# A change to a kernel

A Trainium2 kernel in raw Bass. Each change is traced through the code before it is run; then its result is given, and at the end why.

## The inputs

From the reference program:

~~~python
kernel_name = 'mk_gnn_resnorm_d4_gnn_r32_2a44a5'
~~~

The reference program's inputs, by name, type and shape:

~~~text
x: float32 [3125, 128]
src: int32 [53125]
dst: int32 [53125]
edge_type_8: int32 [53125]
L0_gnn_message_W: float32 [8, 128, 128]
L0_gnn_message_b: float32 [8, 128]
L0_gnn_gru_w_ih: float32 [384, 128]
L0_gnn_gru_w_hh: float32 [384, 128]
L0_gnn_gru_b_ih: float32 [384]
L0_gnn_gru_b_hh: float32 [384]
L1_gnn_W1: float32 [128, 128]
L1_gnn_b1: float32 [128]
L1_gnn_W2: float32 [128, 128]
L1_gnn_b2: float32 [128]
L1_gnn_c1_Wl: float32 [128, 128]
L1_gnn_c1_bl: float32 [128]
L1_gnn_c1_Wr: float32 [128, 128]
L1_gnn_c2_Wl: float32 [128, 128]
L1_gnn_c2_bl: float32 [128]
L1_gnn_c2_Wr: float32 [128, 128]
L2_gnn_weight: float32 [8, 128, 128]
L2_gnn_self_loop_weight: float32 [128, 128]
L2_gnn_bias: float32 [128]
L3_gnn_W: float32 [128, 128]
L3_gnn_att: float32 [4, 64]
L3_gnn_bias: float32 [128]
~~~

## The kernel

This version passes the check below. Parts that the changes do not touch are left out, as marked.

~~~python
import concourse.bass as bass
from concourse import mybir
from concourse.alu_op_type import AluOpType as ALU
from contextlib import ExitStack
F32 = mybir.dt.float32
BF16 = mybir.dt.bfloat16
I32 = mybir.dt.int32
ACT = mybir.ActivationFunctionType
AX = mybir.AxisListType
ds = bass.ds
P = 128
NODES, EDGES, FEAT, TYPES = 3125, 53125, 128, 8
HEADS, HEAD_F = 4, 32
TILES = -(-NODES // P)
PADN = TILES * P
FULL = NODES // P
# ... lines 17 to 32 stand in the diff
AW = 132
TROW = FEAT + HEADS + 6
FAR = 2.0 ** 100
EPS = 1e-5
# ... lines 37 to 62 stand in the diff
        def sb(name, shape, dt=F32):
            return ctx.enter_context(nc.sbuf_tensor(name, shape, dt))
        def sem(name):
            return ctx.enter_context(nc.semaphore(name))
        typed_table = nc.dram_tensor("typed_table", (PADN * TYPES, FEAT), F32, kind="Internal").ap()
        node_table = nc.dram_tensor("node_table", (PADN, FEAT), F32, kind="Internal").ap()
# ... lines 69 to 75 stand in the diff
        hT = sb("hT", [P, PADN])
        rows = sb("rows", [P, TILES * TROW])
        acc = sb("acc", [P, (TILES + 1) * AW])
        work = sb("work", [P, GROUP * TYPES * FEAT])
        typed_out = work[:, :].rearrange("p (j n) -> p j n", j=GROUP)
# ... lines 81 to 92 left out
        identf = sb("identf", [P, P])
# ... lines 94 to 100 left out
        lane = sb("lane", [P, P])
        laneb = sb("laneb", [P, P], BF16)
# ... lines 103 to 113 left out
        e_zero = sb("e_zero", [P, PER])
        rowtot = sb("rowtot", [P, TILES + 1])
        bk = sb("bk", [P, 12, TILES + 1])
        bki = sb("bki", [P, 4, TILES + 1], I32)
        bad = sb("bad", [P, 2])
# ... lines 119 to 136 stand in the diff
        ohm = sb("ohm", [P, SLOTS, HALVES, P], BF16)
        ohT = sb("ohT", [P, SLOTS, HALVES, P])
        aT = sb("aT", [12, SLOTS, HALVES, P], BF16)
        cm = sb("cm", [P, SLOTS, 12])
        lg = sb("lg", [P, SLOTS, 3, HALVES, HEADS])
# ... lines 142 to 151 left out
        den = sb("den", [P, TILES, HEADS])
        spl = sb("spl", [P, 2, TILES, HEADS])
        loaded_x, loaded_w, loaded_e = sem("loaded_x"), sem("loaded_w"), sem("loaded_e")
        pool_seq, const_ready = sem("pool_seq"), sem("const_ready")
        dve_seq, dve_pace = sem("dve_seq"), sem("dve_pace")
        code_ready, order_known = sem("code_ready"), sem("order_known")
        bucket_sums, bucket_base, bad_sum = sem("bucket_sums"), sem("bucket_base"), sem("bad_sum")
# ... lines 159 to 165 stand in the diff
        pace = sem("pace")
        typed_done = [sem(f"typed_done{k}") for k in range(2)]
        typed_evac = [sem(f"typed_evac{k}") for k in range(2)]
        typed_written = [[sem(f"typed_written{k}_{j}") for j in range(GROUP)] for k in range(2)]
        table_written = {k: sem(f"table_written{k}") for k in (1, 2, 4,)}
        arrived = [sem(f"arrived{b}") for b in range(SLOTS)]
        ix_ready = sem("ix_ready")
        oh_ready = sem("oh_ready")
        product = sem("product")
        acc_done = sem("acc_done")
# ... lines 176 to 189 left out
        std_ready = [sem(f"std_ready{k}") for k in range(5)]
        x_ready = [sem(f"x_ready{k}") for k in range(5)]
        x_again = {k: sem(f"x_again{k}") for k in (0, 2, 3,)}
        x_T = {k: sem(f"x_T{k}") for k in (0, 2, 3,)}
        gat_rows, gat_state = sem("gat_rows"), sem("gat_state")
        turned, turned_sb, masked, seg_max = sem("turned"), sem("turned_sb"), sem("masked"), sem("seg_max")
        spread, logits, weights, weighted = sem("spread"), sem("logits"), sem("weights"), sem("weighted")
        out_rows, out_written = sem("out_rows"), sem("out_written")
        block = ctx.enter_context(nc.Block())
# ... lines 199 to 201 left out
        def region(r, width=GW):
            return PS[:, 1024 * r:1024 * r + width]
        def bank(b, n=512, p=P):
            return PS[0:p, 512 * b:512 * b + n]
# ... lines 206 to 247 left out
        def _(pool):
            steps = [0]
            def link(ins):
                steps[0] += 1
                ins.then_inc(pool_seq, 1)
                pool.wait_ge(pool_seq, steps[0])
# ... lines 254 to 263 left out
            link(pool.affine_select(out=ident4[:, :, :], in_=ident4[:, :, :], compare_op=ALU.not_equal, fill=FAR,
                                    base=0, pattern=[[0, HEADS], [-1, P]], channel_multiplier=1))
            link(pool.memset(onesf[:, :], 1.0))
            link(pool.affine_select(out=below[:, :], in_=onesf[:, :], compare_op=ALU.is_gt, fill=0.0,
                                    base=0, pattern=[[1, P]], channel_multiplier=-1))
            link(pool.memset(headsel[:, :, :], 1.0))
            link(pool.affine_select(out=headsel[:, :, :], in_=headsel[:, :, :], compare_op=ALU.is_ge, fill=0.0,
                                    base=0, pattern=[[-3, HEADS], [0, P]], channel_multiplier=1))
            link(pool.affine_select(out=headsel[:, :, :], in_=headsel[:, :, :], compare_op=ALU.is_ge, fill=0.0,
                                    base=2, pattern=[[3, HEADS], [0, P]], channel_multiplier=-1))
# ... lines 274 to 280 stand in the diff
            pool.wait_ge(code_ready, 1)
            pool.wait_ge(order_known, 1)
            disorder = pool.value_load(flag[0:1, 0:1], min_val=0, max_val=1)
            with pool.If(disorder > 0):
                pool.wait_ge(place_ready, 1)
                with pool.Fori(0, PER) as t:
# ... lines 287 to 291 left out
                    pool.indirect_dma_start(list_code, bass.IndirectOffsetOnAxis(ap=scat[:, 0:1], axis=0),
                                            scat[:, 1:2], None).then_inc(scattered, 16)
                    pool.indirect_dma_start(list_dst, bass.IndirectOffsetOnAxis(ap=scat[:, 0:1], axis=0),
                                            scat[:, 2:3], None).then_inc(scattered, 16)
                    pool.wait_ge(scattered, t * 32 + 32)
                    pool.sem_inc(pace, 1)
            with pool.Else():
                pool.dma_start(list_code.rearrange("(p t) a -> p (t a)", t=PER), e_code[:, :]).then_inc(scattered, 16)
# ... lines 300 to 332 stand in the diff
                act.dma_start(wraw[:, n, :], w).then_inc(loaded_w, 16)
# ... lines 334 to 355 left out
            def typed(k):
                def unit(i, j, half, first):
                    u = 2 * j + half
                    act.wait_ge(typed_done[k], i * (2 * GROUP) + u + 1)
                    if not first and half == 0:
                        act.wait_ge(typed_written[k][j], i * 16)
                    act.activation(typed_out[:, j, 512 * half:512 * half + 512], bank(u % 5), ACT.Copy).then_inc(typed_evac[k], 1)
                for j in range(GROUP):
                    for half in range(2):
                        unit(0, j, half, True)
                with act.Fori(1, GROUPS) as i:
                    for j in range(GROUP):
# ... lines 368 to 388 stand in the diff
                act.wait_ge(gates_done, i * 4 + 1)
# ... lines 390 to 395 left out
                act.wait_ge(x_again[0], i + 1)
# ... lines 397 to 403 stand in the diff
                act.wait_ge(linear_done[1], i + 1)
# ... lines 405 to 411 stand in the diff
                act.wait_ge(linear_done[2], i + 1)
                act.activation(cT[:, :], region(1), ACT.Relu, bias=bcol[:, B_C2:B_C2 + 1]).then_inc(hidden_T[2], 1)
                norm(2, i)
# ... lines 415 to 421 stand in the diff
                norm(3, i)
                act.wait_ge(x_again[3], i + 1)
                act.activation(xT[:, ds(i * GW, GW)], region(2), ACT.Copy).then_inc(x_T[3], 1)
            def beat(at):
                w = at(LEAD + LAG_EXP)
                if w.within():
                    act.wait_ge(logits, w.count())
                    act.activation(rescale[:, w.slot, :], dm[:, w.slot, :], ACT.Exp)
                    act.activation(wm[:, w.slot, :, :, HEAD_F], wd[:, w.slot, :, :], ACT.Exp).then_inc(weights, 1)
                u = at(0)
# ... lines 432 to 438 stand in the diff
                    act.activation(oh[:, o.slot, :, :], ohm[:, o.slot, :, :], ACT.Copy, bias=1.0).then_inc(oh_float, 1)
                t = at(LEAD + LAG_TURN)
                if t.within():
# ... lines 442 to 448 stand in the diff
        def _(pe):
            def turn_group(r, source, i):
                for j in range(GROUP):
                    last = pe.transpose(PS[:, 1024 * r + j * P:1024 * r + (j + 1) * P],
                                        source(i, j), identf[:, :])
# ... lines 454 to 483 left out
            def typed(k, w):
                def unit(i, j, half, first):
# ... lines 486 to 490 left out
                    if k == 0:
                        last = pe.matmul(bank(u % 5), onesb[:, :], L0b_parts[:, 512 * half:512 * half + 512], start=False, stop=True)
                    last.then_inc(typed_done[k], 1)
# ... lines 494 to 499 left out
            pe.wait_ge(xT_ready, GROUPS)
# ... lines 501 to 528 stand in the diff
                linear(1, [(wT[:, IH, :], whole(mT)), (wT[:, HH, :], of(xT, i))]).then_inc(gates_done, 1)
# ... lines 530 to 538 left out
                pe.wait_ge(hidden_T[0], i + 1)
# ... lines 540 to 546 stand in the diff
                pe.wait_ge(agg_T[1], i + 1)
# ... lines 548 to 550 left out
                pe.wait_ge(hidden2_T[1], i + 1)
# ... lines 552 to 558 stand in the diff
                pe.wait_ge(agg_T[2], i + 1)
# ... lines 560 to 564 left out
                pe.wait_ge(x_T[2], i + 1)
# ... lines 566 to 572 stand in the diff
                    last = pe.matmul(PS[:, j * P:(j + 1) * P], acc[:, ds(i * (GROUP * AW) + j * AW, P)], identf[:, :],
                                     start=False, stop=True)
                last.then_inc(linear_done[3], 1)
# ... lines 576 to 580 left out
                WA = FEAT + 2 * HEADS
# ... lines 582 to 586 left out
            def beat(at):
# ... lines 588 to 606 left out
                if m.within():
# ... lines 608 to 610 left out
                    for half in range(HALVES):
                        b = 1 + 2 * (m.slot % 2) + half
                        pe.matmul(bank(b), ohm[:, m.slot, half, :], ident4[:, :, :].rearrange("p h e -> p (h e)"), start=True, stop=True)
                        for h in range(HEADS):
                            last = pe.matmul(PS[:, 512 * b + h * P:512 * b + (h + 1) * P], headsel[:, h, :], aT[:, m.slot, half, :],
                                             start=False, stop=True, skip_group_check=True)
                    last.then_inc(masked, 1)
                t = at(LAG_TURN)
                if t.within():
# ... lines 620 to 633 stand in the diff
            def link(ins):
                steps[0] += 1
                ins.then_inc(dve_seq, 1)
                dve.wait_ge(dve_seq, steps[0])
# ... lines 638 to 660 left out
            for b in range(TILES + 1):
                link(dve.tensor_scalar(e_f[:, :], e_g[:, :], float(b), None, ALU.is_equal))
                ins = dve.tensor_reduce(rowtot[:, b:b + 1], e_f[:, :], AX.X, ALU.add)
                if b < TILES:
                    link(ins)
            ins.then_inc(rowtot_ready, 1)
# ... lines 667 to 672 stand in the diff
            link(dve.tensor_tensor_scan(bk[:, END, :], bk[:, CNT, :], bk[:, ZERO, :], 0.0, ALU.add, ALU.add))
            link(dve.tensor_tensor(bk[:, START, :], bk[:, END, :], bk[:, CNT, :], ALU.subtract))
            link(dve.tensor_tensor(base[:, :], bank(7, TILES + 1), bk[:, START, :], ALU.add))
# ... lines 676 to 707 stand in the diff
                dve.memset(e_zero[:, :], 0.0).then_inc(sort_seq, 1)
                dve.wait_ge(sort_seq, 2)
                with dve.Fori(0, TILES + 1) as b:
                    dve.tensor_scalar(e_f[:, :], e_g[:, :], lane[:, ds(b, 1)], None, ALU.is_equal).then_inc(sort_seq, 1)
                    dve.wait_ge(sort_seq, b * 4 + 3)
                    dve.tensor_tensor_scan(e_cum[:, :], e_f[:, :], e_zero[:, :], 0.0, ALU.add, ALU.add).then_inc(sort_seq, 1)
                    dve.wait_ge(sort_seq, b * 4 + 4)
                    dve.scalar_tensor_tensor(out=e_cum[:, :], in0=e_cum[:, :], scalar=base[:, ds(b, 1)], in1=e_f[:, :],
                                             op0=ALU.add, op1=ALU.mult).then_inc(sort_seq, 1)
                    dve.wait_ge(sort_seq, b * 4 + 5)
                    dve.tensor_tensor(e_pos[:, :], e_pos[:, :], e_cum[:, :], ALU.add).then_inc(sort_seq, 1)
                    dve.wait_ge(sort_seq, b * 4 + 6)
                dve.memset(bad[:, 1:2], 0.0).then_inc(place_ready, 1)
            with dve.Else():
                dve.memset(bad[:, 1:2], 0.0).then_inc(place_ready, 1)
# ... lines 723 to 752 stand in the diff
                def beat(at):
                    now, add = at(0), at(3)
                    if now.within():
                        one_hot(k, now)
                    if add.within():
                        tile = tile_of(add)
                        dve.wait_ge(product, add.count(0, k))
                        if add.after(1):
# ... lines 761 to 767 stand in the diff
                def begin(self, i):
                    self.i, self.n = i, 0
                def __call__(self, ins):
                    self.n += 1
                    ins.then_inc(self.s, 1)
# ... lines 773 to 775 left out
            def norm(k, i, seq, source, target):
# ... lines 777 to 780 left out
                for j in range(GROUP):
                    ins = dve.bn_aggr(mv[:, j, :], stats[:, j, :])
                ins.then_inc(var_ready[k], 1)
                dve.wait_ge(std_ready[k], i + 1)
                seq(dve.reciprocal(rs[:, :], sd[:, :]))
                for j in range(GROUP):
                    ins = dve.tensor_scalar(target(i, j), source(j), mv[:, j, 0:1], rs[:, j:j + 1], ALU.subtract, ALU.mult)
                return ins
# ... lines 789 to 795 stand in the diff
            seq = Seq(sem("dve_gru"), 6)
            with dve.Fori(0, GROUPS) as i:
                seq.begin(i)
                cols = ds(i * GW, GW)
# ... lines 800 to 812 left out
                norm(0, i, seq, lambda j: PS[:, 1024 + j * P:1024 + (j + 1) * P], new_x).then_inc(x_ready[0], 1)
                dve.wait_ge(rows_turned_back[0], i + 1)
                dve.tensor_copy(rows[:, cols], region(0)).then_inc(rows_ready[0], 1)
                seq.end()
            def mean(k, i):
                dve.tensor_tensor(mn[:, :].rearrange("p (j d) -> p j d", d=P),
                                  acc[:, ds(i * (GROUP * AW), GROUP * AW)].rearrange("p (j a) -> p j a", a=AW)[:, :, 0:P],
# ... lines 820 to 832 stand in the diff
                mean(2, i)
                dve.wait_ge(hidden_T[2], i + 1)
                dve.tensor_tensor(u1[:, :], xT[:, ds(i * GW, GW)], cT[:, :], ALU.add).then_inc(y_T[2], 1)
                dve.wait_ge(y_turned[2], i + 1)
# ... lines 837 to 843 stand in the diff
                seq.begin(i)
                dve.wait_ge(hidden_T[3], i + 1)
                dve.tensor_tensor(u1[:, :], xT[:, ds(i * GW, GW)], cT[:, :], ALU.add).then_inc(y_T[3], 1)
                dve.wait_ge(y_turned[3], i + 1)
                norm(3, i, seq, lambda j: PS[:, 1024 + j * P:1024 + (j + 1) * P], new_x).then_inc(x_ready[3], 1)
                dve.wait_ge(rows_turned_back[3], i + 1)
                WA = FEAT + 2 * HEADS
# ... lines 851 to 876 left out
            def beat(at):
# ... lines 878 to 926 left out
                if do_m:
                    dve.wait_ge(max_step, m.n * 5 + 5)
                    dve.tensor_scalar(here[:, 4:8], bm[:, s, 4:8], 1.0, None, ALU.mult).then_inc(max_kept, 1)
                if do_a:
                    dve.wait_ge(rescaled, a.count())
                    dve.wait_ge(product, a.count(0, 4))
                    dve.tensor_tensor(sums_here, sums_here, bank(6 + a.slot % 2, AW), ALU.add).then_inc(acc_done, 1)
                if do_w:
                    dve.wait_ge(weights, w.count())
# ... lines 936 to 943 stand in the diff
            seq = Seq(sem("dve_out"), 5)
            with dve.Fori(0, GROUPS) as i:
                seq.begin(i)
                here = acc[:, ds(i * (GROUP * AW), GROUP * AW)].rearrange("p (q f) -> p q f", f=HEAD_F + 1)
# ... lines 948 to 976 left out
~~~

## The check

Each version is built for the chip and then run in the instruction-level simulator with its race detector on. The run must end, and the outputs must be finite and agree with the reference within bounds. A version can fail by a data race, a semaphore race, a deadlock, NaN or inf, wrong values, a read of memory that it has not written, or a refusal by the build. The simulator fills memory that was never written with NaN and refuses most reads of bytes that still belong to an earlier tile.

## Change 1, to the kernel above

~~~diff
--- before.py
+++ after.py
@@ -17,16 +17,11 @@
 LASTN = NODES - FULL * P
 HALVES = 2
 UNIT = HALVES * P
-ROWS = -(-EDGES // UNIT)
-PADE = ROWS * UNIT
+PADE = -(-EDGES // UNIT) * UNIT
 PER = PADE // P
 LASTP = EDGES - (P - 1) * PER
-UNITS = ROWS + TILES - 1
-UJ = 2
-UQ = UNITS // UJ
-P_BITS, UNIT_BITS, TYPE_BITS = P.bit_length() - 1, UNIT.bit_length() - 1, TYPES.bit_length() - 1
+P_BITS, TYPE_BITS = P.bit_length() - 1, TYPES.bit_length() - 1
 SLOTS = 8
-TURNS = UNITS // SLOTS
 GROUP = 5
 GROUPS = TILES // GROUP
 GW = GROUP * P
@@ -37,26 +32,40 @@
 LAG_TURN, LAG_MASK, LAG_MAX, LAG_SPREAD, LAG_LOGIT, LAG_EXP, LAG_WEIGHT, LAG_SUM, LAG_ADD = 0, 1, 2, 3, 3, 4, 4, 5, 6
 LAG_LAST = 6
 LEAD = 3
-assert UQ * UJ == UNITS and TURNS * SLOTS == UNITS and GROUPS * GROUP == TILES and 0 < LASTP <= PER
+class Cut:
+    def __init__(self, halves, uj):
+        self.halves, self.edges = halves, halves * P
+        self.bits = self.edges.bit_length() - 1
+        self.rows = PADE // self.edges
+        self.units = self.rows + TILES - 1
+        self.turns = self.units // SLOTS
+        self.uj, self.uq = uj, self.units // uj
+        assert self.uq * uj == self.units and self.uq <= P and self.turns * SLOTS == self.units
+CHUNKS = Cut(1, 4)
+PAIRS = Cut(HALVES, 2)
+assert GROUPS * GROUP == TILES and 0 < LASTP <= PER
 class Unit:
-    def __init__(self, turn, at):
+    def __init__(self, cut, turn, at):
+        self.cut = cut
         self.n = turn * SLOTS + at
         self.slot = at % SLOTS
         self.round = turn + at // SLOTS
     def count(self, more=0, k=0):
-        return self.n + (1 + more + k * UNITS)
+        return self.n + (1 + more + k * CHUNKS.units)
+    def gathered(self, k):
+        return self.round * (16 * self.cut.halves) + (self.cut.halves + k * CHUNKS.turns) * 16
     def within(self):
-        return not isinstance(self.n, int) or 0 <= self.n < UNITS
+        return not isinstance(self.n, int) or 0 <= self.n < self.cut.units
     def after(self, n):
         return not isinstance(self.n, int) or self.n >= n
-def over_units(eng, step, lag):
+def over_units(eng, cut, step, lag):
     for b in range(SLOTS):
-        step(lambda delay: Unit(0, b - delay))
-    with eng.Fori(1, TURNS) as turn:
+        step(lambda delay: Unit(cut, 0, b - delay))
+    with eng.Fori(1, cut.turns) as turn:
         for b in range(SLOTS):
-            step(lambda delay: Unit(turn, b - delay))
+            step(lambda delay: Unit(cut, turn, b - delay))
     for b in range(lag):
-        step(lambda delay: Unit(TURNS, b - delay))
+        step(lambda delay: Unit(cut, cut.turns, b - delay))
 def build(nc, x, src, dst, etype, L0W, L0b, w_ih, w_hh, b_ih, b_hh, W1, b1, W2, b2, c1l, c1b, c1r,
           c2l, c2b, c2r, L2W, L2S, L2b, L3W, L3a, L3b, out):
     with ExitStack() as ctx:
@@ -69,7 +78,7 @@
         gat_table = nc.dram_tensor("gat_table", (PADN, TROW), F32, kind="Internal").ap()
         list_code = nc.dram_tensor("list_code", (PADE, 1), I32, kind="Internal").ap()
         list_dst = nc.dram_tensor("list_dst", (PADE, 1), I32, kind="Internal").ap()
-        unit_tiles = nc.dram_tensor("unit_tiles", (UNITS, 1), I32, kind="Internal").ap()
+        unit_tiles = {cut: nc.dram_tensor(f"unit_tiles{cut.halves}", (cut.units, 1), I32, kind="Internal").ap() for cut in (CHUNKS, PAIRS)}
         PS = ctx.enter_context(nc.psum_tensor("PS", [P, 8 * 512], F32))
         xn = sb("xn", [P, PADN])
         xT = sb("xT", [P, PADN])
@@ -119,18 +128,20 @@
         flag = sb("flag", [P, 1], I32)
         base = sb("base", [P, TILES + 1])
         scat = sb("scat", [P, 3], I32)
-        pr = sb("pr", [UQ, 6, UJ])
-        prc = sb("prc", [UQ, UJ, TILES])
-        prd = sb("prd", [UQ, UJ, TILES])
-        unit_no = sb("unit_no", [UQ, UJ], I32)
-        unit_row = sb("unit_row", [UQ, UJ], I32)
-        unit_tile = sb("unit_tile", [UQ, UJ], I32)
-        got_i = sb("got_i", [UQ, 2 * UJ, UNIT], I32)
-        got_f = sb("got_f", [UQ, 2 * UJ, UNIT])
-        chunk_code = sb("chunk_code", [P, HALVES, UNITS], I32)
-        chunk_src = sb("chunk_src", [P, HALVES, UNITS], I32)
-        chunk_dst = sb("chunk_dst", [P, HALVES, UNITS])
-        tile_at = sb("tile_at", [1, UNITS], I32)
+        def of_cut(name, shape, dt=F32):
+            return {cut: sb(f"{name}{cut.halves}", shape(cut), dt) for cut in (CHUNKS, PAIRS)}
+        pr = of_cut("pr", lambda c: [c.uq, 3, c.uj])
+        prc = of_cut("prc", lambda c: [c.uq, c.uj, TILES])
+        prd = of_cut("prd", lambda c: [c.uq, c.uj, TILES])
+        unit_no = of_cut("unit_no", lambda c: [c.uq, c.uj], I32)
+        unit_row = of_cut("unit_row", lambda c: [c.uq, c.uj], I32)
+        unit_tile = of_cut("unit_tile", lambda c: [c.uq, c.uj], I32)
+        got_i = of_cut("got_i", lambda c: [c.uq, 2 * c.uj, c.edges], I32)
+        got_f = of_cut("got_f", lambda c: [c.uq, 2 * c.uj, c.edges])
+        unit_code = sb("unit_code", [P, 1, CHUNKS.units], I32)
+        unit_src = of_cut("unit_src", lambda c: [P, c.halves, c.units], I32)
+        unit_dst = of_cut("unit_dst", lambda c: [P, c.halves, c.units])
+        tile_at = of_cut("tile_at", lambda c: [1, c.units], I32)
         ix = sb("ix", [P, SLOTS, HALVES], I32)
         g = sb("g", [P, SLOTS, HALVES, TROW])
         oh = sb("oh", [P, SLOTS, HALVES, P])
@@ -159,7 +170,7 @@
         rowtot_ready, bad_ready = sem("rowtot_ready"), sem("bad_ready")
         place_ready, scattered, list_ready = sem("place_ready"), sem("scattered"), sem("list_ready")
         units_ready, unit_dma = sem("units_ready"), sem("unit_dma")
-        rows_got, rows_float, rows_turned, chunks_ready = sem("rows_got"), sem("rows_float"), sem("rows_turned"), sem("chunks_ready")
+        rows_got, rows_float, rows_turned, lists_ready = sem("rows_got"), sem("rows_float"), sem("rows_turned"), sem("lists_ready")
         weights_turned, weights_ready, att_zeroed = sem("weights_turned"), sem("weights_ready"), sem("att_zeroed")
         tiles_loaded, sort_seq, bias_split, oh_float = sem("tiles_loaded"), sem("sort_seq"), sem("bias_split"), sem("oh_float")
         x_padded, x_turned, xT_ready = sem("x_padded"), sem("x_turned"), sem("xT_ready")
@@ -274,7 +285,8 @@
             link(pool.iota(lane_i[:, :], pattern=[[1, P]], base=0, channel_multiplier=0))
             link(pool.tensor_copy(lane[:, :], lane_i[:, :]))
             link(pool.tensor_copy(laneb[:, :], lane_i[:, :]))
-            link(pool.iota(unit_no[:, :], pattern=[[UQ, UJ]], base=0, channel_multiplier=1))
+            for cut in (CHUNKS, PAIRS):
+                link(pool.iota(unit_no[cut][:, :], pattern=[[cut.uq, cut.uj]], base=0, channel_multiplier=1))
             link(pool.memset(epst[:, :], EPS))
             link(pool.memset(onesb[:, :], 1.0))
             pool.memset(g[:, :, :, :], 1.0).then_inc(const_ready, 1)
@@ -300,33 +312,37 @@
                 pool.dma_start(list_dst.rearrange("(p t) a -> p (t a)", t=PER), e_dst[:, :]).then_inc(scattered, 16)
                 pool.wait_ge(scattered, 32)
                 pool.sem_inc(pace, 1)
-            pool.wait_ge(units_ready, 1)
-            code_rows = list_code.rearrange("(r e) a -> r (e a)", e=UNIT)
-            dst_rows = list_dst.rearrange("(r e) a -> r (e a)", e=UNIT)
-            for j in range(UJ):
-                where = bass.IndirectOffsetOnAxis(ap=unit_row[:, j:j + 1], axis=0)
-                pool.indirect_dma_start(got_i[:, j, :], None, code_rows, where).then_inc(rows_got, 16)
-                pool.indirect_dma_start(got_i[:, UJ + j, :], None, dst_rows, where).then_inc(rows_got, 16)
-            pool.dma_start(unit_tiles.rearrange("(j p) a -> p (j a)", p=UQ), unit_tile[:, :], allow_slow_non_contiguous=True).then_inc(unit_dma, 16)
-            pool.wait_ge(unit_dma, 16)
-            pool.dma_start(tile_at[:, :], unit_tiles.rearrange("n a -> a n")).then_inc(tiles_loaded, 16)
-            def gathers(k, table, width, written, total):
+            for at, cut in enumerate((CHUNKS, PAIRS)):
+                pool.wait_ge(units_ready, at + 1)
+                pool.sem_inc(pace, 1)
+                code_rows = list_code.rearrange("(r e) a -> r (e a)", e=cut.edges)
+                dst_rows = list_dst.rearrange("(r e) a -> r (e a)", e=cut.edges)
+                for j in range(cut.uj):
+                    where = bass.IndirectOffsetOnAxis(ap=unit_row[cut][:, j:j + 1], axis=0)
+                    pool.indirect_dma_start(got_i[cut][:, j, :], None, code_rows, where).then_inc(rows_got, 16)
+                    pool.indirect_dma_start(got_i[cut][:, cut.uj + j, :], None, dst_rows, where).then_inc(rows_got, 16)
+                pool.dma_start(unit_tiles[cut].rearrange("(j p) a -> p (j a)", p=cut.uq), unit_tile[cut][:, :],
+                               allow_slow_non_contiguous=True).then_inc(unit_dma, 16)
+            pool.wait_ge(unit_dma, 32)
+            for cut in (CHUNKS, PAIRS):
+                pool.dma_start(tile_at[cut][:, :], unit_tiles[cut].rearrange("n a -> a n")).then_inc(tiles_loaded, 16)
+            def gathers(k, cut, table, width, written, total):
                 for s in written:
                     pool.wait_ge(s, total)
                 def beat(u):
                     u = u(0)
                     pool.wait_ge(ix_ready, u.count(0, k))
                     pool.sem_inc(pace, 1)
-                    for half in range(HALVES):
+                    for half in range(cut.halves):
                         pool.indirect_dma_start(g[:, u.slot, half, 0:width], None, table,
                                                 bass.IndirectOffsetOnAxis(ap=ix[:, u.slot, half:half + 1], axis=0))\
                             .then_inc(arrived[u.slot], 16)
-                over_units(pool, beat, 0)
-            gathers(0, typed_table, FEAT, typed_written[0], 16 * GROUPS)
-            gathers(1, node_table, FEAT, [table_written[1]], 16 * GROUPS)
-            gathers(2, node_table, FEAT, [table_written[2]], 16 * GROUPS)
-            gathers(3, typed_table, FEAT, typed_written[1], 16 * GROUPS)
-            gathers(4, gat_table, TROW, [table_written[4]], 16)
+                over_units(pool, cut, beat, 0)
+            gathers(0, CHUNKS, typed_table, FEAT, typed_written[0], 16 * GROUPS)
+            gathers(1, CHUNKS, node_table, FEAT, [table_written[1]], 16 * GROUPS)
+            gathers(2, CHUNKS, node_table, FEAT, [table_written[2]], 16 * GROUPS)
+            gathers(3, CHUNKS, typed_table, FEAT, typed_written[1], 16 * GROUPS)
+            gathers(4, PAIRS, gat_table, TROW, [table_written[4]], 16)
         @block.scalar
         def _(act):
             for n, w in ((W1i, W1), (W2i, W2), (C1L, c1l), (C1R, c1r), (C2L, c2l), (C2R, c2r), (L3i, L3W)):
@@ -368,21 +384,23 @@
                         for half in range(2):
                             unit(i, j, half, False)
             typed(0)
-            act.wait_ge(rows_turned, 1)
-            act.activation(chunk_code[:, :, :].rearrange("p a u -> p (a u)"), bank(0, HALVES * UNITS), ACT.Copy).then_inc(chunks_ready, 1)
-            act.activation(chunk_dst[:, :, :].rearrange("p a u -> p (a u)"), bank(1, HALVES * UNITS), ACT.Copy).then_inc(chunks_ready, 1)
+            for at, (cut, codes) in enumerate(((CHUNKS, unit_code), (PAIRS, unit_src[PAIRS]))):
+                act.wait_ge(rows_turned, at + 1)
+                for q, cols in enumerate((codes, unit_dst[cut])):
+                    act.activation(cols[:, :, :].rearrange("p a u -> p (a u)"), bank(2 * at + q, cut.halves * cut.units), ACT.Copy)\
+                        .then_inc(lists_ready, 1)
             def columns(k, cols):
                 def beat(u):
                     u = u(0)
                     if u.after(SLOTS):
                         act.wait_ge(product, u.count(-SLOTS, k))
-                    act.activation(ix[:, u.slot, :], cols[:, :, ds(u.n, 1)].rearrange("p a b -> p (a b)"), ACT.Copy).then_inc(ix_ready, 1)
-                over_units(act, beat, 0)
+                    act.activation(ix[:, u.slot, 0:1], cols[:, 0, ds(u.n, 1)], ACT.Copy).then_inc(ix_ready, 1)
+                over_units(act, CHUNKS, beat, 0)
             def norm(k, i):
                 act.wait_ge(var_ready[k], i + 1)
                 act.activation(sd[:, :], mv[:, :, 1], ACT.Sqrt, bias=epst[:, 0:1]).then_inc(std_ready[k], 1)
-            act.wait_ge(chunks_ready, 3)
-            columns(0, chunk_code)
+            act.wait_ge(lists_ready, 5)
+            columns(0, unit_code)
             with act.Fori(0, GROUPS) as i:
                 act.wait_ge(agg_turned[0], i + 1)
                 act.activation(mT[:, :], region(0), ACT.Copy).then_inc(agg_T[0], 1)
@@ -397,7 +415,7 @@
                 act.activation(xT[:, ds(i * GW, GW)], region(2), ACT.Copy).then_inc(x_T[0], 1)
                 act.wait_ge(linear_done[0], i + 1)
                 act.activation(hT[:, ds(i * GW, GW)], region(3), ACT.Relu, bias=bcol[:, B1:B1 + 1]).then_inc(hidden_T[0], 1)
-            columns(1, chunk_src)
+            columns(1, unit_src[CHUNKS])
             with act.Fori(0, GROUPS) as i:
                 act.wait_ge(agg_turned[1], i + 1)
                 act.activation(mT[:, :], region(0), ACT.Copy).then_inc(agg_T[1], 1)
@@ -405,7 +423,7 @@
                 act.activation(cT[:, :], region(1), ACT.Relu, bias=bcol[:, B_C1:B_C1 + 1]).then_inc(hidden_T[1], 1)
                 act.wait_ge(linear2_done[1], i + 1)
                 act.activation(hT[:, ds(i * GW, GW)], region(2), ACT.Relu, bias=bcol[:, B2:B2 + 1]).then_inc(hidden2_T[1], 1)
-            columns(2, chunk_src)
+            columns(2, unit_src[CHUNKS])
             with act.Fori(0, GROUPS) as i:
                 act.wait_ge(agg_turned[2], i + 1)
                 act.activation(mT[:, :], region(0), ACT.Copy).then_inc(agg_T[2], 1)
@@ -415,7 +433,7 @@
                 act.wait_ge(x_again[2], i + 1)
                 act.activation(xT[:, ds(i * GW, GW)], region(3), ACT.Copy).then_inc(x_T[2], 1)
             typed(1)
-            columns(3, chunk_code)
+            columns(3, unit_code)
             with act.Fori(0, GROUPS) as i:
                 act.wait_ge(linear_done[3], i + 1)
                 act.activation(cT[:, :], region(0), ACT.Relu, bias=bcol[:, B_L2:B_L2 + 1]).then_inc(hidden_T[3], 1)
@@ -432,7 +450,7 @@
                 if u.within():
                     if u.after(SLOTS):
                         act.wait_ge(weighted, u.count(-SLOTS))
-                    act.activation(ix[:, u.slot, :], chunk_src[:, :, ds(u.n, 1)].rearrange("p a b -> p (a b)"), ACT.Copy).then_inc(ix_ready, 1)
+                    act.activation(ix[:, u.slot, :], unit_src[PAIRS][:, :, ds(u.n, 1)].rearrange("p a b -> p (a b)"), ACT.Copy).then_inc(ix_ready, 1)
                 o = at(LEAD)
                 if o.within():
                     act.wait_ge(oh_ready, o.count(0, 4))
@@ -442,7 +460,7 @@
                     act.wait_ge(turned, t.count())
                     act.activation(ohT[:, t.slot, :, :].rearrange("p a e -> p (a e)"), bank(0, UNIT), ACT.Identity, bias=onesf[:, 0:1])
                     act.activation(aT[:, t.slot, :, :].rearrange("p a e -> p (a e)"), PS[0:12, UNIT:2 * UNIT], ACT.Copy).then_inc(turned_sb, 1)
-            over_units(act, beat, LEAD + LAG_LAST)
+            over_units(act, PAIRS, beat, LEAD + LAG_LAST)
             with act.Fori(0, GROUPS) as i:
                 norm(4, i)
         @block.tensor
@@ -501,28 +519,28 @@
             pe.wait_ge(bias_split, 1)
             typed(0, L0W_sb)
             pe.wait_ge(typed_evac[0], 10 * GROUPS)
-            pe.wait_ge(rows_float, 1)
-            for q in range(2):
-                for half in range(HALVES):
-                    for j in range(UJ):
-                        at = 512 * q + half * UNITS + j * UQ
-                        last = pe.transpose(PS[:, at:at + UQ], got_f[:, q * UJ + j, half * P:(half + 1) * P], identf[0:UQ, 0:UQ])
-            last.then_inc(rows_turned, 1)
-            pe.wait_ge(chunks_ready, 2)
+            for at, cut in enumerate((CHUNKS, PAIRS)):
+                pe.wait_ge(rows_float, at + 1)
+                for q in range(2):
+                    for half in range(cut.halves):
+                        for j in range(cut.uj):
+                            col = 512 * (2 * at + q) + half * cut.units + j * cut.uq
+                            last = pe.transpose(PS[:, col:col + cut.uq], got_f[cut][:, q * cut.uj + j, half * P:(half + 1) * P],
+                                                identf[0:cut.uq, 0:cut.uq])
+                last.then_inc(rows_turned, 1)
+            pe.wait_ge(lists_ready, 4)
             def sums(k, width):
                 def beat(u):
                     u = u(0)
                     pe.wait_ge(oh_ready, u.count(0, k))
                     if u.after(4):
                         pe.wait_ge(acc_done, u.count(-4, k))
-                    pe.wait_ge(arrived[u.slot], (u.round + (1 + k * TURNS)) * (16 * HALVES))
-                    for half in range(HALVES):
-                        last = pe.matmul(bank(u.slot % 4, width), oh[:, u.slot, half, :], g[:, u.slot, half, 0:width],
-                                         start=(half == 0), stop=(half == HALVES - 1))
-                    last.then_inc(product, 1)
-                over_units(pe, beat, 0)
+                    pe.wait_ge(arrived[u.slot], u.gathered(k))
+                    pe.matmul(bank(u.slot % 4, width), oh[:, u.slot, 0, :], g[:, u.slot, 0, 0:width],
+                              start=True, stop=True).then_inc(product, 1)
+                over_units(pe, CHUNKS, beat, 0)
             sums(0, FEAT + 1)
-            pe.wait_ge(acc_done, 1 * UNITS)
+            pe.wait_ge(acc_done, 1 * CHUNKS.units)
             for i in range(GROUPS):
                 turn_group(0, lambda i, j: acc[:, ds(i * (GROUP * AW) + j * AW, P)], i).then_inc(agg_turned[0], 1)
                 pe.wait_ge(agg_T[0], i + 1)
@@ -540,7 +558,7 @@
                 turn_group(0, lambda i, j: hT[:, ds(i * GW + j * P, P)], i).then_inc(rows_turned_back[0], 1)
                 pe.wait_ge(rows_ready[0], i + 1)
             sums(1, FEAT)
-            pe.wait_ge(acc_done, 2 * UNITS)
+            pe.wait_ge(acc_done, 2 * CHUNKS.units)
             for i in range(GROUPS):
                 pe.wait_ge(mean_ready[1], i + 1)
                 turn_group(0, lambda i, j: mn[:, j * P:(j + 1) * P], i).then_inc(agg_turned[1], 1)
@@ -552,7 +570,7 @@
                 turn_group(3, lambda i, j: hT[:, ds(i * GW + j * P, P)], i).then_inc(rows_turned_back[1], 1)
                 pe.wait_ge(rows_ready[1], i + 1)
             sums(2, FEAT)
-            pe.wait_ge(acc_done, 3 * UNITS)
+            pe.wait_ge(acc_done, 3 * CHUNKS.units)
             for i in range(GROUPS):
                 pe.wait_ge(mean_ready[2], i + 1)
                 turn_group(0, lambda i, j: mn[:, j * P:(j + 1) * P], i).then_inc(agg_turned[2], 1)
@@ -566,7 +584,7 @@
             typed(1, L2W_sb)
             pe.wait_ge(typed_evac[1], 10 * GROUPS)
             sums(3, FEAT)
-            pe.wait_ge(acc_done, 4 * UNITS)
+            pe.wait_ge(acc_done, 4 * CHUNKS.units)
             for i in range(GROUPS):
                 for j in range(GROUP):
                     pe.matmul(PS[:, j * P:(j + 1) * P], selfw[:, :], xT[:, ds(i * GW + j * P, P)], start=True, stop=False)
@@ -620,14 +638,14 @@
                     pe.wait_ge(oh_ready, t.count(0, 4))
                     if t.after(1):
                         pe.wait_ge(turned_sb, t.count(-1))
-                    pe.wait_ge(arrived[t.slot], (t.round + (1 + 4 * TURNS)) * (16 * HALVES))
+                    pe.wait_ge(arrived[t.slot], t.gathered(4))
                     for half in range(HALVES):
                         pe.matmul(PS[:, half * P:(half + 1) * P], ohm[:, t.slot, half, :], identb[:, :], start=True, stop=True)
                     for half in range(HALVES):
                         last = pe.matmul(PS[0:12, UNIT + half * P:UNIT + (half + 1) * P],
                                          g[:, t.slot, half, FEAT + HEADS:TROW].bitcast(BF16), identb[:, :], start=True, stop=True)
                     last.then_inc(turned, 1)
-            over_units(pe, beat, LAG_LAST)
+            over_units(pe, PAIRS, beat, LAG_LAST)
         @block.vector
         def _(dve):
             steps = [0]
@@ -667,6 +685,33 @@
             dve.wait_ge(bad_sum, 1)
             dve.tensor_scalar(flag[:, :], bank(5, 1), 1.0, None, ALU.min).then_inc(order_known, 1)
             CNT, END, START, FIRST, LAST, NUM, PEND, PSTART, SHIFT, HAS, ZERO = range(11)
+            NO, TILE, ROW = range(3)
+            def units_of(cut):
+                link(dve.tensor_single_scalar(bki[:, 2, :], bki[:, 0, :], cut.bits, ALU.arith_shift_right))
+                link(dve.tensor_single_scalar(bki[:, 3, :], bki[:, 1, :], cut.bits, ALU.arith_shift_right))
+                link(dve.tensor_copy(bk[:, FIRST, :], bki[:, 2, :]))
+                link(dve.tensor_copy(bk[:, LAST, :], bki[:, 3, :]))
+                link(dve.tensor_scalar(bk[:, HAS, :], bk[:, CNT, :], 1.0, None, ALU.min))
+                link(dve.tensor_tensor(bk[:, NUM, :], bk[:, LAST, :], bk[:, FIRST, :], ALU.subtract))
+                link(dve.scalar_tensor_tensor(out=bk[:, NUM, :], in0=bk[:, NUM, :], scalar=1.0, in1=bk[:, HAS, :],
+                                              op0=ALU.add, op1=ALU.mult))
+                link(dve.tensor_tensor_scan(bk[:, PEND, :], bk[:, NUM, :], bk[:, ZERO, :], 0.0, ALU.add, ALU.add))
+                link(dve.tensor_tensor(bk[:, PSTART, :], bk[:, PEND, :], bk[:, NUM, :], ALU.subtract))
+                link(dve.tensor_tensor(bk[:, SHIFT, :], bk[:, FIRST, :], bk[:, PSTART, :], ALU.subtract))
+                link(dve.tensor_copy(pr[cut][:, NO, :], unit_no[cut][:, :]))
+                shape = [cut.uq, cut.uj, TILES]
+                def per_tile(ap):
+                    return ap.unsqueeze(1).broadcast_to(shape)
+                def per_unit(ap):
+                    return ap.unsqueeze(2).broadcast_to(shape)
+                link(dve.tensor_tensor(prc[cut][:, :, :], per_unit(pr[cut][:, NO, :]), per_tile(bk[0:cut.uq, PEND, 0:TILES]), ALU.is_ge))
+                link(dve.tensor_reduce(pr[cut][:, TILE, :], prc[cut][:, :, :], AX.X, ALU.add))
+                link(dve.tensor_tensor(prd[cut][:, :, :], per_unit(pr[cut][:, TILE, :]), per_tile(lane[0:cut.uq, 0:TILES]), ALU.is_equal))
+                link(dve.tensor_tensor(prd[cut][:, :, :], prd[cut][:, :, :], per_tile(bk[0:cut.uq, SHIFT, 0:TILES]), ALU.mult))
+                link(dve.tensor_reduce(pr[cut][:, ROW, :], prd[cut][:, :, :], AX.X, ALU.add))
+                link(dve.tensor_tensor(pr[cut][:, ROW, :], pr[cut][:, ROW, :], pr[cut][:, NO, :], ALU.add))
+                link(dve.tensor_copy(unit_tile[cut][:, :], pr[cut][:, TILE, :]))
+                return dve.tensor_scalar(unit_row[cut][:, :], pr[cut][:, ROW, :], float(cut.rows - 1), None, ALU.min)
             dve.wait_ge(bucket_base, 1)
             link(dve.tensor_copy(bk[:, CNT, :], bank(6, TILES + 1)))
             link(dve.memset(bk[:, ZERO, :], 0.0))
@@ -676,32 +721,8 @@
             link(dve.tensor_scalar(base[:, :], base[:, :], -1.0, None, ALU.add))
             link(dve.tensor_copy(bki[:, 0, :], bk[:, START, :]))
             link(dve.tensor_scalar(bki[:, 1, :], bk[:, END, :], -1.0, 0.0, ALU.add, ALU.max))
-            link(dve.tensor_single_scalar(bki[:, 2, :], bki[:, 0, :], UNIT_BITS, ALU.arith_shift_right))
-            link(dve.tensor_single_scalar(bki[:, 3, :], bki[:, 1, :], UNIT_BITS, ALU.arith_shift_right))
-            link(dve.tensor_copy(bk[:, FIRST, :], bki[:, 2, :]))
-            link(dve.tensor_copy(bk[:, LAST, :], bki[:, 3, :]))
-            link(dve.tensor_scalar(bk[:, HAS, :], bk[:, CNT, :], 1.0, None, ALU.min))
-            link(dve.tensor_tensor(bk[:, NUM, :], bk[:, LAST, :], bk[:, FIRST, :], ALU.subtract))
-            link(dve.scalar_tensor_tensor(out=bk[:, NUM, :], in0=bk[:, NUM, :], scalar=1.0, in1=bk[:, HAS, :],
-                                          op0=ALU.add, op1=ALU.mult))
-            link(dve.tensor_tensor_scan(bk[:, PEND, :], bk[:, NUM, :], bk[:, ZERO, :], 0.0, ALU.add, ALU.add))
-            link(dve.tensor_tensor(bk[:, PSTART, :], bk[:, PEND, :], bk[:, NUM, :], ALU.subtract))
-            link(dve.tensor_tensor(bk[:, SHIFT, :], bk[:, FIRST, :], bk[:, PSTART, :], ALU.subtract))
-            NO, TILE, ROW = range(3)
-            link(dve.tensor_copy(pr[:, NO, :], unit_no[:, :]))
-            shape = [UQ, UJ, TILES]
-            def per_tile(ap):
-                return ap.unsqueeze(1).broadcast_to(shape)
-            def per_unit(ap):
-                return ap.unsqueeze(2).broadcast_to(shape)
-            link(dve.tensor_tensor(prc[:, :, :], per_unit(pr[:, NO, :]), per_tile(bk[0:UQ, PEND, 0:TILES]), ALU.is_ge))
-            link(dve.tensor_reduce(pr[:, TILE, :], prc[:, :, :], AX.X, ALU.add))
-            link(dve.tensor_tensor(prd[:, :, :], per_unit(pr[:, TILE, :]), per_tile(lane[0:UQ, 0:TILES]), ALU.is_equal))
-            link(dve.tensor_tensor(prd[:, :, :], prd[:, :, :], per_tile(bk[0:UQ, SHIFT, 0:TILES]), ALU.mult))
-            link(dve.tensor_reduce(pr[:, ROW, :], prd[:, :, :], AX.X, ALU.add))
-            link(dve.tensor_tensor(pr[:, ROW, :], pr[:, ROW, :], pr[:, NO, :], ALU.add))
-            link(dve.tensor_copy(unit_tile[:, :], pr[:, TILE, :]))
-            dve.tensor_scalar(unit_row[:, :], pr[:, ROW, :], float(ROWS - 1), None, ALU.min).then_inc(units_ready, 1)
+            for cut in (CHUNKS, PAIRS):
+                units_of(cut).then_inc(units_ready, 1)
             disorder = dve.value_load(flag[0:1, 0:1], min_val=0, max_val=1)
             with dve.If(disorder > 0):
                 dve.memset(e_pos[:, :], 0.0).then_inc(sort_seq, 1)
@@ -723,30 +744,31 @@
             dve.wait_ge(loaded_w, 16 * 29)
             link(dve.tensor_tensor(bcol[:, B_R:B_R + 1], bcol[:, B_IH:B_IH + 1], bcol[:, B_HH:B_HH + 1], ALU.add))
             link(dve.tensor_tensor(bcol[:, B_Z:B_Z + 1], bcol[:, B_IH + 1:B_IH + 2], bcol[:, B_HH + 1:B_HH + 2], ALU.add))
-            dve.wait_ge(rows_got, 16 * 2 * UJ)
-            link(dve.tensor_copy(got_f[:, 0:UJ, :], got_i[:, 0:UJ, :]))
-            link(dve.tensor_scalar(pr[:, TILE, :], pr[:, TILE, :], float(-P), None, ALU.mult))
-            for j in range(UJ):
-                ins = dve.tensor_scalar(got_f[:, UJ + j, :], got_i[:, UJ + j, :], pr[:, TILE, j:j + 1], None, ALU.add)
-            ins.then_inc(rows_float, 1)
-            dve.wait_ge(chunks_ready, 2)
-            dve.tensor_single_scalar(chunk_src[:, :, :], chunk_code[:, :, :], TYPE_BITS, ALU.arith_shift_right).then_inc(chunks_ready, 1)
-            dve.wait_ge(tiles_loaded, 16)
+            for cut, arrived_rows in ((CHUNKS, CHUNKS.uj), (PAIRS, CHUNKS.uj + PAIRS.uj)):
+                dve.wait_ge(rows_got, 16 * 2 * arrived_rows)
+                if cut is PAIRS:
+                    link(dve.tensor_single_scalar(got_i[cut][:, 0:cut.uj, :], got_i[cut][:, 0:cut.uj, :], TYPE_BITS, ALU.arith_shift_right))
+                link(dve.tensor_copy(got_f[cut][:, 0:cut.uj, :], got_i[cut][:, 0:cut.uj, :]))
+                link(dve.tensor_scalar(pr[cut][:, TILE, :], pr[cut][:, TILE, :], float(-P), None, ALU.mult))
+                for j in range(cut.uj):
+                    ins = dve.tensor_scalar(got_f[cut][:, cut.uj + j, :], got_i[cut][:, cut.uj + j, :], pr[cut][:, TILE, j:j + 1], None, ALU.add)
+                ins.then_inc(rows_float, 1)
+            dve.wait_ge(lists_ready, 4)
+            dve.tensor_single_scalar(unit_src[CHUNKS][:, :, :], unit_code[:, :, :], TYPE_BITS, ALU.arith_shift_right).then_inc(lists_ready, 1)
+            dve.wait_ge(tiles_loaded, 32)
             def one_hot(k, u):
                 if u.after(SLOTS):
                     dve.wait_ge(product, u.count(-SLOTS, k))
-                for half in range(HALVES):
-                    last = dve.tensor_scalar(oh[:, u.slot, half, :], lane[:, :], chunk_dst[:, half, ds(u.n, 1)], None, ALU.is_equal)
-                last.then_inc(oh_ready, 1)
+                dve.tensor_scalar(oh[:, u.slot, 0, :], lane[:, :], unit_dst[CHUNKS][:, 0, ds(u.n, 1)], None, ALU.is_equal).then_inc(oh_ready, 1)
             def one_hot_less_one(u):
                 if u.after(SLOTS):
                     dve.wait_ge(product, u.count(-SLOTS, 4))
                 for half in range(HALVES):
-                    last = dve.tensor_scalar(ohm[:, u.slot, half, :], laneb[:, :], chunk_dst[:, half, ds(u.n, 1)], 1.0,
+                    last = dve.tensor_scalar(ohm[:, u.slot, half, :], laneb[:, :], unit_dst[PAIRS][:, half, ds(u.n, 1)], 1.0,
                                              ALU.is_equal, ALU.subtract)
                 last.then_inc(oh_ready, 1)
             def tile_of(u):
-                return dve.value_load(tile_at[0:1, ds(u.n, 1)], min_val=0, max_val=TILES)
+                return dve.value_load(tile_at[u.cut][0:1, ds(u.n, 1)], min_val=0, max_val=TILES)
             def sums(k, width):
                 dve.memset(acc[:, :], 0.0).then_inc(acc_zero, 1)
                 dve.wait_ge(acc_zero, k + 1)
@@ -761,7 +783,7 @@
                             dve.wait_ge(acc_done, add.count(-1, k))
                         dve.tensor_tensor(acc_cols(tile, width), acc_cols(tile, width), bank(add.slot % 4, width),
                                           ALU.add).then_inc(acc_done, 1)
-                over_units(dve, beat, 3)
+                over_units(dve, CHUNKS, beat, 3)
             class Seq:
                 def __init__(self, s, per):
                     self.s, self.per, self.i, self.n = s, per, 0, 0
@@ -789,7 +811,7 @@
             def new_x(i, j):
                 return xn[:, ds(i * GW + j * P, P)]
             sums(0, FEAT + 1)
-            dve.wait_ge(acc_done, 1 * UNITS)
+            dve.wait_ge(acc_done, 1 * CHUNKS.units)
             degree = acc[:, :].rearrange("p (t a) -> p t a", a=AW)[:, 0:TILES, FEAT]
             link(dve.tensor_scalar(rdeg[:, :], degree, 1.0, None, ALU.max))
             link(dve.reciprocal(rdeg[:, :], rdeg[:, :]))
@@ -820,13 +842,13 @@
                                   rdeg[:, ds(i * GROUP, GROUP)].unsqueeze(2).broadcast_to([P, GROUP, P]), ALU.mult)\
                     .then_inc(mean_ready[k], 1)
             sums(1, FEAT)
-            dve.wait_ge(acc_done, 2 * UNITS)
+            dve.wait_ge(acc_done, 2 * CHUNKS.units)
             with dve.Fori(0, GROUPS) as i:
                 mean(1, i)
                 dve.wait_ge(rows_turned_back[1], i + 1)
                 dve.tensor_copy(rows[:, ds(i * GW, GW)], region(3)).then_inc(rows_ready[1], 1)
             sums(2, FEAT)
-            dve.wait_ge(acc_done, 3 * UNITS)
+            dve.wait_ge(acc_done, 3 * CHUNKS.units)
             seq = Seq(sem("dve_sage"), 2)
             with dve.Fori(0, GROUPS) as i:
                 seq.begin(i)
@@ -837,7 +859,7 @@
                 norm(2, i, seq, lambda j: PS[:, 2048 + j * P:2048 + (j + 1) * P], new_x).then_inc(x_ready[2], 1)
                 seq.end()
             sums(3, FEAT)
-            dve.wait_ge(acc_done, 4 * UNITS)
+            dve.wait_ge(acc_done, 4 * CHUNKS.units)
             seq = Seq(sem("dve_rel"), 2)
             rows_t = rows[:, :].rearrange("p (t d) -> p t d", d=TROW)
             with dve.Fori(0, GROUPS) as i:
@@ -936,8 +958,8 @@
                     dve.tensor_tensor(wm[:, w.slot, :, :, 0:HEAD_F], g[:, w.slot, :, 0:FEAT].rearrange("p a (h f) -> p a h f", h=HEADS),
                                       wm[:, w.slot, :, :, HEAD_F:HEAD_F + 1].broadcast_to([P, HALVES, HEADS, HEAD_F]), ALU.mult)\
                         .then_inc(weighted, 1)
-            over_units(dve, beat, LAG_LAST)
-            dve.wait_ge(acc_done, 5 * UNITS)
+            over_units(dve, PAIRS, beat, LAG_LAST)
+            dve.wait_ge(acc_done, 4 * CHUNKS.units + PAIRS.units)
             accv = acc[:, 0:TILES * AW].rearrange("p (t h f) -> p t h f", t=TILES, h=HEADS)
             link(dve.tensor_scalar(den[:, :, :], accv[:, :, :, HEAD_F], 1e-10, None, ALU.max))
             link(dve.reciprocal(den[:, :, :], den[:, :, :]))
~~~

### Trace

1. The hunks in order.
   - Constants: UNITS, UQ, UJ and TURNS give way to `class Cut`, with CHUNKS and PAIRS. `Unit` and `over_units` take a cut, and `gathered` is new.
   - DRAM: `unit_tiles` becomes one table per cut.
   - SBUF: `pr`, `prc`, `prd`, `unit_*`, `got_i`, `got_f`, `tile_at` become one per cut. `chunk_code/src/dst` become `unit_code/src/dst`.
   - Semaphores: `chunks_ready` is renamed `lists_ready`.
   - Pool: two iotas, row gathers for both cuts on `rows_got`, `unit_dma` to 32, `tiles_loaded` to 32, gathers per cut.
   - Scalar: evacuates banks 0 to 3, and `columns` uses half 0 only.
   - Tensor: transposes per cut into banks 0 to 3, and one matmul per unit in `sums`.
   - Vector: `units_of` runs twice, the row conversion runs twice, and one-hots and `acc_done` totals follow the cuts.

2. Constants by hand. TILES = 25 and ceil(53125/256) = 208, so PADE = 53248 and PER = 416. CHUNKS: edges 128, bits 7, rows 416, units 440, turns 55, uj 4, uq 110. PAIRS: edges 256, bits 8, rows 208, units 232, turns 29, uj 2, uq 116. The asserts hold: 110*4 = 440, 55*8 = 440, 116*2 = 232, 29*8 = 232, and both uq are at most 128.

3. Counts across phases. Phases 0 to 3 use CHUNKS, so phase k begins at k*440 in `count`, and phase 4 begins at 1760. The last wait is `4 * CHUNKS.units + PAIRS.units` = 1992, matching one `acc_done` per unit. For `arrived[b]`, each CHUNKS phase adds 55*16 = 880. `gathered(0)` at round 0 gives 16, and at round 54 gives 880. Phase 1, round 0, gives (1+55)*16 = 896. Phase 4, round 0, gives (2+220)*16 = 3552 = 3520 + 32, and round 28 gives 4448. These agree with the increments.

4. Could `sums` stall? At PE unit 4 the wait is `acc_done` ≥ 1. The Vector step 3 makes one-hot 3 and then adds unit 0, after `product` ≥ 1. One-hot 8 waits for `product` ≥ 1, already met. A middle trip, turn 30, slot 2, has n = 242: PE waits `acc_done` ≥ 239, supplied at Vector step 241. In the tail, b = 0, 1, 2 add units 437, 438, 439, while `now.within()` is false at 440. No cycle appears. The single matmul has `start=True, stop=True`, so nothing depends on older PSUM bits.

5. Transposes and banks. For CHUNKS, col = 512*q + j*110, up to 330+110 = 440, inside banks 0 and 1. For PAIRS, col = 512*(2+q) + half*232 + j*116, ending at 464 within banks 2 and 3. Scalar reads banks 0 and 1 after `rows_turned` ≥ 1 while PE may write banks 2 and 3. The banks differ, which the PSUM page of the Trainium skill allows. Before `sums` reuses banks 0 to 3, `pe.wait_ge(lists_ready, 4)` covers all four Scalar copies. Scalar gives 4 and Vector waits for 4 before adding the fifth, so that chain closes.

6. Who writes the new names? `unit_no[cut]` comes from Pool's linked iotas. `unit_src[PAIRS]` is Scalar's copy of the already shifted codes. `unit_src[CHUNKS]` is shifted on Vector from `unit_code`, and `act.wait_ge(lists_ready, 5)` precedes its use. `tile_at` is read after `tiles_loaded` ≥ 32, the total of both loads. `unit_dma` is waited at 32, also its total. The integer shift in place on `got_i[PAIRS]` is linked before the copy reads it. `unit_row` is clamped to 415 or 207, so indices stay in the row tables.

7. `units_of` twice. Each writer is linked except the last `tensor_scalar`, which writes `unit_row[CHUNKS]` and raises `units_ready`. The second call writes `bki[:, 2:4]`, `bk` and the PAIRS tiles. None of these is an operand of that last instruction. Both `units_ready` increments are Vector's in order, so Pool's waits 1 and 2 have one meaning each.

8. Now `rows_got`. For CHUNKS Pool issues 4*2 = 8 indirect DMAs, 128 in total. It then issues the `unit_tiles` DMA without waiting, runs `pool.wait_ge(units_ready, 2)`, and issues four PAIRS DMAs on the same `rows_got`, 64 more. Vector waits `dve.wait_ge(rows_got, 16 * 2 * arrived_rows)`, which is 128 for CHUNKS and 192 for PAIRS. Are the PAIRS gathers held until the CHUNKS gathers land? `units_ready` 2 needs only Vector arithmetic, and Vector raises it before it reaches `rows_got`. `unit_dma` is awaited only after the loop. `pool.sem_inc(pace, 1)` is an increment and holds nothing.

9. So up to twelve gathers can be in flight on one semaphore with a wait at 128 of 192. Could queue order on Pool save it? The DMA page of the Trainium skill says that each engine posts its own +1, that nothing orders DMAs across the 16 engines, and that two DMAs in flight sharing a semaphore can satisfy the earlier wait through the later one's early completions. With 112 from seven CHUNKS gathers and 16 from PAIRS gathers, the value is 128 while a CHUNKS gather is still partial. Vector would then read `got_i[CHUNKS]` early through `tensor_copy(got_f[cut][:, 0:cut.uj, :], ...)`. The second wait, 192, is a total and is safe.

10. Does the old form carry the same fault? It waited for 16*2*2 = 64, the total ever added, so no other increment could meet it. The partial threshold is new.

11. Space: the second `got_i` and `got_f` add 8192 bytes, the columns 3424, `tile_at` 1760, and `prc` with `prd` 800, about 14 KiB in all per partition. The full SBUF total cannot be formed, since many declarations are left out.

12. Weighing: arithmetic, banks, phase counts and writers all close. The `rows_got` wait at 128 can be met by increments of the PAIRS gathers, with no line ordering them after the CHUNKS gathers. A race detector is expected to object to that wait before any value is wrong. An early read of `got_i[CHUNKS]` would be its consequence, either as a data race or as unwritten bytes. A refusal for space is a lesser possibility. The forecast is a semaphore race.

Verdict before the run: it fails with a semaphore race (chance of passing: 23 in 100).

### Result

The version failed with a semaphore race.

~~~text
SemaphoreRace: DVE (I-3990) waits for semaphore $119 rows_got >= 128, which can be met by Pool (I-355) (incremented it to 16), Pool (I-358) (incremented it to 32), Pool (I-361) (incremented it to 48), Pool (I-364) (incremented it to 64), Pool (I-367) (incremented it to 80), Pool (I-370) (incremented it to 96), Pool (I-373) (incremented it to 112), Pool (I-376) (incremented it to 128) and also by Pool (I-367) (incremented it to 80), Pool (I-370) (incremented it to 96), Pool (I-373) (incremented it to 112), Pool (I-376) (incremented it to 128), Pool (I-382) (incremented it to 144), Pool (I-385) (incremented it to 160), Pool (I-388) (incremented it to 176), Pool (I-391) (incremented it to 192): on hardware the wait may pass after either.
~~~

## Trying a fix

Steps 8 and 9 already found it. On `rows_got`, the eight CHUNKS gathers are the message's increments to 16 through 128 and the four PAIRS gathers those to 144 through 192. A repair can order the latter after the former; one wait on Pool does so without another semaphore.

~~~diff
--- before.py
+++ after.py
@@ -315,4 +315,6 @@
             for at, cut in enumerate((CHUNKS, PAIRS)):
                 pool.wait_ge(units_ready, at + 1)
+                if cut is PAIRS:
+                    pool.wait_ge(rows_got, 16 * 2 * CHUNKS.uj)
                 pool.sem_inc(pace, 1)
                 code_rows = list_code.rearrange("(r e) a -> r (e a)", e=cut.edges)
~~~

Pool issues no PAIRS gather until `rows_got` is 128, so those increments follow both the new wait and the increments that Vector's first wait counts. The totals 128 and 192 stay. No deadlock should appear: the CHUNKS gathers need only lists that Pool has already written, and no later Pool step. The remaining risk is a fault that this early failure hid, in the unprinted lines or in the phase 3 to phase 4 change of cut. Chance of passing: 84 in 100.

The patched version passed the check.

The pass confirms that the new Pool wait closes the `rows_got` race and that no hidden fault stops the check; the patched version was not run on a chip. It cures the fault but adds more order than needed: all PAIRS row gathers and their `unit_tiles` DMA lose their overlap with the CHUNKS gathers. The forecast's "need only lists" is false: those gathers also read `unit_row[cut]`, which Vector writes before `units_ready`. The check asks for no further wait.

## Why change 1 failed

The rule is the message's: a wait must not be one that either of two different sets of increments can meet. The DMA page of the Trainium skill gives the reason, since a later DMA's engine completions can fill the count. An uncounted increment is safe when it is ordered after the wait or after the counted ones. The old kernel was protected because its wait was for the whole total. By the same page a chip is exposed too: `tensor_copy` into `got_f[CHUNKS]` could read rows not yet landed.

The trace in hindsight. The forecast before the run of change 1 was right. Steps 8 and 9 decided it, and both hold. Step 9's example, 112 from seven CHUNKS gathers and 16 from PAIRS, differs from the set that the message lists, four of each batch, but is the same fault. Step 11 could not form the full space total, since declarations are left out; the failing version itself was built and ran as far as the race detector, and the patched version, which changes no buffer, passed, so the fear of a refusal for space is closed. Step 12 put the early read as a consequence; the message names only the semaphore.

To carry over. When a single batch of DMAs becomes two batches on one semaphore, check that any wait for less than the final total is protected by something that holds the later batch until the earlier one has landed or until that wait has passed; a wait on unrelated arithmetic does not.
